# A change to a kernel

A Trainium2 kernel in raw Bass. Each change is traced through the code before it is run; then its result is given, and at the end why.

## The inputs

From the reference program:

~~~python
kernel_name = 'mk_xattn_ffn_d1_seqx_r8_da9ce2'
~~~

The reference program's inputs, by name, type and shape:

~~~text
x: float32 [16, 64, 128]
ctx_1024: float32 [16, 64, 128]
L0_xattn_igate_kernel: float32 [384, 8]
L0_xattn_igate_bias: float32 [8]
L0_xattn_fgate_kernel: float32 [384, 8]
L0_xattn_fgate_bias: float32 [8]
L0_xattn_outnorm_weight: float32 [8, 16]
L0_ffn_g1: float32 [128]
L0_ffn_be1: float32 [128]
L0_ffn_mix_w: float32 [128, 128]
L0_ffn_mix_b: float32 [128]
L0_ffn_g2: float32 [128]
L0_ffn_be2: float32 [128]
L0_ffn_router_w: float32 [128, 8]
L0_ffn_w1: float32 [8, 128, 512]
L0_ffn_b1: float32 [8, 512]
L0_ffn_w2: float32 [8, 512, 128]
L0_ffn_b2: float32 [8, 128]
~~~

## The kernel

This version passes the check below. Parts that the changes do not touch are left out, as marked.

~~~python
from contextlib import ExitStack
import concourse.bass as bass
from concourse import mybir
ALU = mybir.AluOpType
ACT = mybir.ActivationFunctionType
AX = mybir.AxisListType
F32 = mybir.dt.float32
F32R = mybir.dt.float32r
BF16 = mybir.dt.bfloat16
B, S, E, NH = 16, 64, 128, 8
DH = E // NH
NT = B * S // 128
NX, F = 8, 512
FC = F // 128
TOK = B * S
RS_WRITTEN = [0, 1, 2, 4, 5, 7, 8, 9]
W0, W1, W2, W3, W4, W5, W6, W7 = 11, 23, 3, 0, 2, 4, 1, 4
B1_AT, G1_AT, G2_AT, B2_AT, NVEC = 0, NX * FC, NX * FC + 2, NX * FC + 4, NX * FC + 4 + NX
NEG = -1.0e30
LOWEST = -3.0e38
UW = DH + 2
EARLY, LAST = 2, NX * FC - 1
T_BANK, Z_BANK = (4, 3), (5, 2)
ORDER = [jp * (NT // 2) + jh for jh in range(NT // 2) for jp in range(2)]
class Steps:
    def __init__(self, engine, sem):
        self.engine, self.sem, self.n = engine, sem, 0
    def mark(self, instruction):
        instruction.then_inc(self.sem, 1)
        self.n += 1
    def wait(self):
        self.engine.wait_ge(self.sem, self.n)
    def then(self, instruction):
        self.mark(instruction)
        self.wait()
def build(nc, x, ctx_in, ig_k, ig_b, fg_k, fg_b, onorm_w, g1, be1, mix_w, mix_b, g2, be2,
          router_w, w1, b1, w2, b2, out):
    stack = ExitStack()
    with stack:
        def sb(name, shape, dt=F32):
            return stack.enter_context(nc.sbuf_tensor(name, shape, dt))
        def sem(name):
            return stack.enter_context(nc.semaphore(name))
        ident = sb("ident", [128, 128])
        ident_r = sb("ident_r", [128, 128], F32R)
        ident_bf = sb("ident_bf", [128, 128], BF16)
        eye2 = sb("eye2", [128, S])
# ... lines 48 to 55 left out
        zeros = sb("zeros", [128, S])
# ... lines 57 to 63 left out
        k_m = comb_all[:, 4:6].rearrange("p a (j g b t) -> p (a j) g b t", g=2, b=2, t=S)
# ... lines 65 to 71 left out
        vecs = sb("vecs", [NVEC, 128])
        vecs_t = sb("vecs_t", [128, NVEC])
# ... lines 74 to 89 left out
        a_blk = sb("a_blk", [128, 2, NT * NH])
        c_blk = sb("c_blk", [128, 2, NT * NH])
        top_a = sb("top_a", [128, S])
        top_hi = sb("top_hi", [128, S], F32R)
        top_lo = sb("top_lo", [128, S], F32R)
        m_full = sb("m_full", [128, S])
# ... lines 96 to 99 left out
        cmat = sb("cmat", [128, 2, NH, S])
# ... lines 101 to 150 left out
        comb_dram = nc.dram_tensor("comb_dram", (NX, TOK), F32, kind="Internal").ap()
        ps = stack.enter_context(nc.psum_tensor("ps", [128, 8, 512], F32))
        names = (
# ... lines 154 to 158 left out
            "a_k a_q a_v2 a_exp a_ln a_cblk a_em a_dec a_usq a_rs a_nrow a_zn a_nt a_n2 a_rexp a_combt a_h a_hi a_vecs a_id "
            "a_ct t_ctx t_q t_gates t_cs t_at t_ct t_em t_vecs t_l t_qk t_pv t_nrow t_z t_n2 t_router t_combt "
            "t_up t_down t_acc t_fin"
        ).split()
        s = {n: sem(n) for n in names}
        ld_raw = [s["ld_raw0"], s["ld_raw1"]]
        def u_half(half):
            v = ps[:, 4 + 2 * half:6 + 2 * half, 0:2 * NH * UW]
            return v.rearrange("p j (c d) -> p j c d", d=UW)
        blk = (stack.enter_context(nc.Block()))
        xv = x.rearrange("(j b) s (g e) -> b s j g e", b=2, g=2)
        cv = ctx_in.rearrange("(j b) s (g e) -> b s j g e", b=2, g=2)
        x1v = x1.rearrange("p j (g e) -> p j g e", g=2)
        cxv = cx.rearrange("p j (g e) -> p j g e", g=2)
        x2v = x.rearrange("(jp t) s e -> jp s t e", jp=2)
        outv = out.rearrange("(jp t) s e -> jp s t e", jp=2)
        def load_raw(eng, e, slot):
            if isinstance(e, int):
                a, b = w1[e], w2[e]
            else:
                a, b = w1[bass.ds(e, 1), :, :].squeeze(0), w2[bass.ds(e, 1), :, :].squeeze(0)
            eng.dma_start(raw[:, slot, 0:F], a).then_inc(ld_raw[slot], 16)
            eng.dma_start(raw[:, slot, F:2 * F].rearrange("p (c d) -> p c d", c=FC),
                          b.rearrange("(c p) d -> p c d", p=128)).then_inc(ld_raw[slot], 16)
        def q_diag(engine, n, done, own_wait=False):
            j = ORDER[n]
            engine.wait_ge(s["a_q"], j // 4 + 1)
            engine.wait_ge(s["c_small"], 3)
            if n >= 4:
                engine.wait_ge(s["t_qk"], n - 3)
            for rh in range(2):
                rows = slice(64 * rh, 64 * rh + 64)
                for g in range(2):
                    engine.tensor_tensor(qd[rows, n % 4, g], q_t[rows, j, rh ^ g, None, :].to_broadcast([64, 4, S]),
                                         e4[rows, :, None].to_broadcast([64, 4, S]), ALU.mult).then_inc(done, 1)
                if own_wait:
                    engine.wait_ge(done, 4 * (n // 2) + 2 * (rh + 1))
        @blk.sync
        def _(sp):
            sp.dma_start(x1v[0:64], xv[0]).then_inc(s["ld_x"], 16)
            for g in range(2):
                sp.dma_start(x1v[64:128, :, 1 - g], xv[1, :, :, g]).then_inc(s["ld_x"], 16)
            sp.dma_start(cxv[0:64], cv[0]).then_inc(s["ld_ctx"], 16)
            for g in range(2):
                sp.dma_start(cxv[64:128, :, 1 - g], cv[1, :, :, g]).then_inc(s["ld_ctx"], 16)
            for half in range(2):
                for n, kern in ((0, fg_k), (1, ig_k)):
                    sp.dma_start(wg[64 * half:64 * half + 64, :, :, 8 * n:8 * n + 8],
                                 kern.rearrange("(c g r) h -> r c g h", c=3, g=2)).then_inc(s["ld_gate"], 16)
            for n, bias in ((0, fg_b), (1, ig_b)):
                sp.dma_start(gbias[:, 8 * n:8 * n + 8],
                             bias.rearrange("(a h) -> a h", a=1).to_broadcast([128, NH])).then_inc(s["ld_gate"], 16)
            for jp in range(2):
                sp.dma_start(x2[64 * jp:64 * jp + 64], x2v[jp]).then_inc(s["ld_x2"], 16)
            load_raw(sp, 0, 0)
            sp.dma_start(vecs[B1_AT:G1_AT, :], b1.rearrange("e (c f) -> (e c) f", f=128)).then_inc(s["ld_vecs"], 16)
            for n, v in enumerate((g1, be1, g2, be2)):
                sp.dma_start(vecs[G1_AT + n:G1_AT + n + 1, :], v.rearrange("(a n) -> a n", a=1)).then_inc(s["ld_vecs"], 16)
            sp.dma_start(vecs[B2_AT:NVEC, :], b2).then_inc(s["ld_vecs"], 16)
            sp.dma_start(onw[:], onorm_w.rearrange("h d -> (h d)").rearrange("(a n) -> a n", a=1)
                         .to_broadcast([128, E])).then_inc(s["ld_onw"], 16)
            sp.dma_start(mixw[:], mix_w).then_inc(s["ld_mix"], 16)
            sp.dma_start(mixb[:], mix_b.rearrange("(a n) -> a n", a=1)).then_inc(s["ld_mix"], 16)
            sp.dma_start(rw[:], router_w).then_inc(s["ld_rw"], 16)
            load_raw(sp, 1, 1)
            def load_next(e, slot):
                sp.wait_ge(s["v_whi"], e - 1)
                sp.wait_ge(s["p_wlo"], e - 1)
                load_raw(sp, e, slot)
            load_next(2, 0)
            load_next(3, 1)
            sp.wait_ge(s["a_combt"], 2)
            sp.dma_start(comb_dram, comb_t[:]).then_inc(s["comb_out"], 16)
            sp.wait_ge(s["comb_out"], 16)
            for done, e0, n in ((s["comb_first"], 0, 2), (s["comb_rest"], 2, NX - 2)):
                sp.dma_start(comb_all[:, e0:e0 + n, :],
                             comb_dram[e0:e0 + n, :].rearrange("(a e) t -> a e t", a=1)
                             .to_broadcast([128, n, TOK])).then_inc(done, 16)
            with sp.Fori(2, NX // 2) as i:
                for slot in range(2):
                    load_next(2 * i + slot, slot)
            for half in range(2):
                h4 = slice(4 * half, 4 * half + 4)
                sp.wait_ge(s["v_fin"], half + 1)
                for jp in range(2):
                    sp.dma_start(outv[jp, :, h4], fin[64 * jp:64 * jp + 64, h4]).then_inc(s["out_done"], 16)
            sp.wait_ge(s["out_done"], 64)
        @blk.gpsimd
        def _(pool):
# ... lines 248 to 255 left out
            pool.wait_ge(s["c_ident"], 1)
            pool.tensor_tensor(eye2[:], ident[:, 0:S], ident[:, S:128], ALU.add).then_inc(s["c_small"], 1)
            k.then(pool.affine_select(out=tri[:], in_=tri[:], compare_op=ALU.is_ge, fill=0.0, base=0,
                                      pattern=[[1, 128]], channel_multiplier=-1))
# ... lines 260 to 265 left out
            k.then(pool.tensor_scalar(e8[:], e8[:], DH ** -0.5, None, ALU.mult))
            pool.tensor_tensor(e4[:], e8[:, 0:4], e8[:, 4:8], ALU.add).then_inc(s["c_small"], 1)
            pool.affine_select(out=head_of_row[:], in_=head_of_row[:], compare_op=ALU.is_equal, fill=0.0, base=0,
                               pattern=[[-1, NH], [-NH, 16]], channel_multiplier=1).then_inc(s["c_masks"], 1)
# ... lines 270 to 284 left out
                pool.wait_ge(s["c_v2zero"], b + 2)
            def weigh_heads(half):
                pool.wait_ge(s["v_uc"], half + 1)
                pool.tensor_tensor(ucw[:, 4 * half:4 * half + 4], uc[:, half].rearrange("p (t e) -> p t e", e=E),
                                   onw[:, None, :].to_broadcast([128, 4, E]), ALU.mult).then_inc(s["p_ucw"], 1)
            def first_norm(half):
                pool.wait_ge(s["v_mr1"], half + 1)
                for i in range(4):
                    pool.tensor_scalar(y0[:, 4 * half + i], x_mid[:, 4 * half + i], r1[:, half, 0, i:i + 1],
                                       mr1[:, half, 0, i:i + 1], ALU.mult, ALU.add).then_inc(s["p_y0"], 1)
            def w_low(e, slot):
                pool.wait_ge(s["v_whi"], e + 1)
                pool.tensor_tensor(w_lo[:, slot, :], raw[:, slot, :], w_hi[:, slot, :].bitcast(F32), ALU.subtract
                                   ).then_inc(s["p_wlo"], 1)
            q_diag(pool, 1, s["p_qd"], own_wait=True)
            q_diag(pool, 3, s["p_qd"], own_wait=True)
            q_diag(pool, 5, s["p_qd"], own_wait=True)
            w_low(0, 0)
            q_diag(pool, 7, s["p_qd"], own_wait=True)
            pool.wait_ge(s["ld_onw"], 16)
            weigh_heads(0)
            w_low(1, 1)
            weigh_heads(1)
            first_norm(0)
            first_norm(1)
            with pool.Fori(1, NX // 2) as i:
                for slot in range(2):
                    w_low(2 * i + slot, slot)
        @blk.scalar
        def _(act):
            act.preload_act_table_set("natural_log_exp_and_others")
            act.wait_ge(s["c_ident"], 1)
            act.activation(ident_r[:], ident[:], ACT.Copy).then_inc(s["a_id"], 1)
            act.activation(ident_bf[:], ident[:], ACT.Copy).then_inc(s["a_id"], 1)
            def rsqrt_guess(u, k, n):
                act.wait_ge(s["v_rs"], RS_WRITTEN[k])
                act.activation(rs_ln[:, u, 0:n], rs_in[:, u, 0:n], ACT.Ln).then_inc(s["a_rs"], 1)
                act.wait_ge(s["a_rs"], 2 * k - 1)
                act.activation(rs_0[:, u, 0:n], rs_ln[:, u, 0:n], ACT.Exp, scale=-0.5).then_inc(s["a_rs"], 1)
            rsqrt_guess(0, 1, NT)
            for a in range(2):
                act.wait_ge(s["t_ctx"], 4 * (a + 1))
                act.activation(c_t[:, 4 * a:4 * a + 4].rearrange("p j b t -> p (j b t)"), ps[:, 2 + a, :],
                               ACT.Copy).then_inc(s["a_ct"], 1)
            for a in range(2):
                act.wait_ge(s["t_q"], 4 * (a + 1))
                act.activation(q_t[:, 4 * a:4 * a + 4].rearrange("p j b t -> p (j b t)"), ps[:, a, :],
                               ACT.Copy).then_inc(s["a_q"], 1)
            act.wait_ge(s["c_kzero"], 1)
            kv = k_m.rearrange("p (a j) g b t -> p a j g b t", a=2)
            pv = ps[:, 2:4, :].rearrange("p a (j b t) -> p a j b t", j=4, b=2)
            for a in range(2):
                for rh in range(2):
                    for b in range(2):
                        act.activation(kv[64 * rh:64 * rh + 64, a, :, rh ^ b, b, :],
                                       pv[64 * rh:64 * rh + 64, a, :, b, :], ACT.Copy).then_inc(s["a_k"], 1)
            act.wait_ge(s["v_absf"], 1)
            act.activation(ef[:], absf[:], ACT.Exp, scale=-1.0).then_inc(s["a_exp"], 1)
            act.wait_ge(s["a_exp"], 1)
            act.activation(lnf[:], ef[:], ACT.Ln, bias=1.0).then_inc(s["a_ln"], 1)
            act.wait_ge(s["c_v2zero"], 3)
            cb = cx.rearrange("p j (g h d) -> p j g h d", g=2, h=4)
            act.activation(v2[0:64, :, :, 0, 0:DH], cx[0:64].rearrange("p j (h d) -> p j h d", h=NH),
                           ACT.Copy).then_inc(s["a_v2"], 1)
            act.wait_ge(s["t_cs"], 1)
            act.wait_ge(s["v_a"], 2)
            act.wait_ge(s["c_blkzero"], 2)
            for b in range(2):
                act.activation(c_blk[64 * b:64 * b + 64, b, :], ps[64 * b:64 * b + 64, 5, 0:64],
                               ACT.Copy).then_inc(s["a_cblk"], 1)
            act.wait_ge(s["t_vecs"], 1)
            act.activation(vecs_t[:], ps[:, 7, 256:256 + NVEC], ACT.Copy).then_inc(s["a_vecs"], 1)
            for g in range(2):
                act.activation(v2[64:128, :, 4 * g:4 * g + 4, 1, 0:DH], cb[64:128, :, 1 - g],
                               ACT.Copy).then_inc(s["a_v2"], 1)
            act.wait_ge(s["c_pick"], 1)
            act.activation(pick_r[:], pick[:], ACT.Copy).then_inc(s["a_id"], 1)
            def decay(j):
                act.wait_ge(s["t_l"], j + 1)
                if j >= 2:
                    act.wait_ge(s["v_c"], j - 1)
                act.activation(dec[:, j % 2, :], ps[:, j % 2, :], ACT.Exp).then_inc(s["a_dec"], 1)
            def centred_squares(half):
                act.wait_ge(s["v_uc"], half + 1)
                act.activation(usq[:, half, :], uc[:, half, :], ACT.Square).then_inc(s["a_usq"], 1)
            def centre_first(out, src, bias, scale, sem_a):
                for i in range(4):
                    act.activation(out[:, i], src[:, i], ACT.Identity, bias=bias[:, i:i + 1],
                                   scale=scale[:, i:i + 1]).then_inc(sem_a, 1)
            def affine_t(half, out, col, sem_t, sem_a):
                act.wait_ge(sem_t, 4 * (half + 1))
                act.activation(out[:, 512 * half:512 * half + 512], ps[:, T_BANK[half], :], ACT.Identity,
                               bias=vecs_t[:, col + 1:col + 2], scale=vecs_t[:, col:col + 1]).then_inc(sem_a, 1)
            for n in range(NT):
                if n == 6:
                    rsqrt_guess(1, 2, 32)
                decay(n)
                if n == 0:
                    act.wait_ge(s["t_em"], 2)
                    act.activation(em[:].rearrange("p jh b h -> p b jh h"),
                                   ps[:, 6, 128:192].rearrange("p (b jh h) -> p b jh h", b=2, h=NH),
                                   ACT.Exp, scale=-1.0).then_inc(s["a_em"], 1)
                if n == 5:
                    centred_squares(0)
            rsqrt_guess(3, 3, 8)
            centred_squares(1)
            rsqrt_guess(2, 4, 32)
            act.wait_ge(s["v_mr1"], 1)
            centre_first(nrow, x_mid, mr1[:, 0, 1], r1[:, 0, 1], s["a_nrow"])
            affine_t(0, n_t, G1_AT, s["t_nrow"], s["a_nt"])
            rsqrt_guess(4, 5, 8)
            affine_t(1, n_t, G1_AT, s["t_nrow"], s["a_nt"])
            rsqrt_guess(5, 6, 4)
            act.wait_ge(s["v_mr2"], 1)
            centre_first(zn, ps[:, Z_BANK[0], :].rearrange("p (i e) -> p i e", e=E), mr2[:], r2[:, 0:4], s["a_zn"])
            rsqrt_guess(6, 7, 4)
# ... lines 401 to 443 left out
        def _(dve):
            k = Steps(dve, s["v_chain"])
            dve.memset(zeros[:], 0.0).then_inc(s["v_small"], 1)
            for e in range(NX):
                m = dve.memset(rank[:, e:e + 1], float(NX - e))
            m.then_inc(s["v_small"], 1)
            dve.memset(ones_row[:], 1.0).then_inc(s["v_small"], 1)
            dve.memset(k_m, 0.0).then_inc(s["c_kzero"], 1)
            dve.memset(a_blk[:], 0.0).then_inc(s["c_blkzero"], 1)
            dve.memset(c_blk[:], 0.0).then_inc(s["c_blkzero"], 1)
            dve.wait_ge(s["ld_x"], 48)
            for j in range(NT):
                dve.bn_stats(stats[:, j], x1[:, j]).then_inc(s["v_stats"], 1)
            for j in range(NT):
                dve.wait_ge(s["v_stats"], j + 1)
                dve.bn_aggr(mv[:, j], stats[:, j]).then_inc(s["v_stats"], 1)
            def rsqrt_begin(u, n, mark=True):
                k.mark(dve.tensor_scalar(rs_h[:, u, 0:n], rs_in[:, u, 0:n], -0.5, None, ALU.mult))
            def rsqrt_end(u, n, guess, dst, times=None):
                dve.wait_ge(s["a_rs"], 2 * guess)
                r0 = rs_0[:, u, 0:n]
                k.mark(dve.tensor_tensor(rs_t[:, u, 0:n], r0, r0, ALU.mult))
                if times is not None:
                    k.mark(dve.tensor_tensor(rs_q[:, u, 0:n], r0, times, ALU.mult))
                    r0 = rs_q[:, u, 0:n]
                k.wait()
                k.then(dve.tensor_tensor(rs_h[:, u, 0:n], rs_t[:, u, 0:n], rs_h[:, u, 0:n], ALU.mult))
                dve.scalar_tensor_tensor(out=dst, in0=rs_h[:, u, 0:n], scalar=1.5, in1=r0, op0=ALU.add,
                                         op1=ALU.mult).then_inc(s["v_newton"], 1)
            dve.wait_ge(s["v_stats"], 2 * NT)
            dve.tensor_scalar(rs_in[:, 0, 0:NT], mv[:, :, 1], 1e-5, None, ALU.add).then_inc(s["v_rs"], 1)
            dve.wait_ge(s["v_rs"], 1)
            rsqrt_begin(0, NT)
# ... lines 477 to 481 left out
            dve.wait_ge(s["ld_gate"], 96)
            dve.tensor_tensor(wc[0:64], wg[0:64, 1], wg[0:64, 2], ALU.add).then_inc(s["v_wc"], 1)
            for b in range(2):
                dve.tensor_tensor(wc[64:128, b], wg[64:128, 1, 1 - b], wg[64:128, 2, 1 - b], ALU.add
# ... lines 486 to 490 left out
            dve.tensor_reduce(vsum[:].rearrange("p j h -> p (j h)"), cx.rearrange("p j (h d) -> p (j h) d", d=DH),
                              axis=AX.X, op=ALU.add).then_inc(s["v_vsum"], 1)
            q_diag(dve, 0, s["v_qd"])
            dve.wait_ge(s["t_gates"], NT)
            dve.tensor_tensor(gates[:], ps[:, 4, 0:128].rearrange("p (j g) -> p j g", g=16),
                              gbias[:, None, :].to_broadcast([128, NT, 16]), ALU.add).then_inc(s["v_gates"], 1)
            dve.wait_ge(s["v_gates"], 1)
            dve.scalar_tensor_tensor(out=absf[:], in0=gates[:, :, 0:8], scalar=-1.0, in1=gates[:, :, 0:8],
                                     op0=ALU.mult, op1=ALU.max).then_inc(s["v_absf"], 1)
            dve.wait_ge(s["v_vsum"], 1)
            dve.wait_ge(s["c_v2zero"], 3)
# ... lines 502 to 509 left out
            dve.wait_ge(s["c_masks"], 3)
            dve.tensor_reduce(h8[:], head_of_row[:], axis=AX.X, op=ALU.add).then_inc(s["v_h8"], 1)
            dve.wait_ge(s["t_cs"], 1)
            for b in range(2):
                rows = slice(64 * b, 64 * b + 64)
                dve.tensor_tensor(a_blk[rows, b].rearrange("p (j h) -> p j h", h=NH), gates[rows, :, 8:16],
                                  ps[rows, 5, 0:64].rearrange("p (j h) -> p j h", h=NH), ALU.subtract
                                  ).then_inc(s["v_a"], 1)
            dve.wait_ge(s["v_a"], 2)
            for b in range(2):
                rows = slice(64 * b, 64 * b + 64)
                dve.tensor_copy(a_hi[rows, :], a_blk[rows, b]).then_inc(s["v_ahl"], 1)
            dve.wait_ge(s["v_ahl"], 2)
            for b in range(2):
                rows = slice(64 * b, 64 * b + 64)
                dve.tensor_tensor(a_lo[rows, :], a_blk[rows, b], a_hi[rows, :].bitcast(F32), ALU.subtract
                                  ).then_inc(s["v_ahl"], 1)
            dve.wait_ge(s["t_at"], 1)
            dve.tensor_tensor_scan(out=top_a[:], data0=zeros[:], data1=ps[:, 6, 0:64], initial=LOWEST,
                                   op0=ALU.add, op1=ALU.max).then_inc(s["v_scan"], 1)
            dve.wait_ge(s["v_scan"], 1)
            k.then(dve.tensor_copy(top_hi[:], top_a[:]))
            k.then(dve.tensor_tensor(top_lo[:], top_a[:], top_hi[:].bitcast(F32), ALU.subtract))
            dve.wait_ge(s["v_h8"], 1)
            for src, dst in ((top_hi, topx_hi), (top_lo, topx_lo)):
                dve.scalar_tensor_tensor(out=dst[:], in0=src[:, None, :].bitcast(F32).to_broadcast([128, NH, S]),
                                         scalar=-1.0, in1=h8[:, :, None].to_broadcast([128, NH, S]),
                                         op0=ALU.mult, op1=ALU.mult).then_inc(s["v_topx"], 1)
            dve.wait_ge(s["t_ct"], 1)
            dve.tensor_tensor(m_full[:], ps[:, 7, 0:64], top_a[:], ALU.add).then_inc(s["v_m"], 1)
            def weigh(j):
                dve.wait_ge(s["t_qk"], j + 1)
                dve.wait_ge(s["a_dec"], j + 1)
                if j >= 2:
                    dve.wait_ge(s["t_pv"], j - 1)
                dve.tensor_tensor(cmat[:, j % 2].rearrange("p h s -> p (h s)"), ps[:, 2 + j % 2, :],
                                  dec[:, j % 2, :], ALU.mult).then_inc(s["v_c"], 1)
            def w_high(e, slot):
                if not (isinstance(e, int) and e < 2):
                    dve.wait_ge(s["t_down"], FC * e - FC)
                dve.tensor_scalar(b1_now[:, slot, :], vecs_t[:, bass.ds(FC * e, FC)], 1.0, None, ALU.mult
                                  ).then_inc(s["v_b1"], 1)
                dve.wait_ge(ld_raw[slot], e_loaded(e, slot))
                dve.tensor_scalar(w_hi[:, slot, :], raw[:, slot, :], 1.0, None, ALU.mult).then_inc(s["v_whi"], 1)
            def e_loaded(e, slot):
                return (e - slot) * 16 + 32
            def heads_centre(half):
                u = u_half(half)
                sums = u[:, :, :, DH]
                v = lambda t: t[:, half].rearrange("p (j c) -> p j c", j=2)
                dve.wait_ge(s["t_pv"], 4 * (half + 1))
# ... lines 561 to 563 left out
                k.then(dve.scalar_tensor_tensor(out=v(t1), in0=sums, scalar=-1.0, in1=emv,
                                                op0=ALU.mult, op1=ALU.max))
                k.mark(dve.tensor_tensor(v(nrm), sums, v(t1), ALU.max))
                ucv = uc[:, half].rearrange("p (j c d) -> p j c d", j=2, d=DH)
                dve.tensor_tensor(ucv, u[:, :, :, 0:DH], v(hmean)[:, :, :, None].to_broadcast([128, 2, 16, DH]),
# ... lines 569 to 573 left out
            def heads_norm(half, guess):
                u = 1 + half
                dve.wait_ge(s["v_uc"], half + 1)
                dve.wait_ge(s["a_usq"], half + 1)
                k.then(dve.tensor_reduce(v16[:, half], usq[:, half].rearrange("p (c d) -> p c d", d=DH), axis=AX.X,
                                         op=ALU.add))
                k.then(dve.tensor_tensor(hv[:, half], v16[:, half], rn2[:, half], ALU.mult))
                dve.tensor_scalar(rs_in[:, u, :], hv[:, half], 1.0 / DH, 1e-6, ALU.mult, ALU.add
                                  ).then_inc(s["v_rs"], 1)
                dve.wait_ge(s["v_rs"], RS_WRITTEN[guess])
                rsqrt_begin(u, 32)
            def heads_scale(half, guess):
                rsqrt_end(1 + half, 32, guess, hf[:, half], rn[:, half])
                dve.wait_ge(s["v_newton"], guess)
                dve.wait_ge(s["p_ucw"], half + 1)
                h4 = slice(4 * half, 4 * half + 4)
                k.mark(dve.tensor_tensor(att[:, h4].rearrange("p t (h d) -> p (t h) d", d=DH),
                                         ucw[:, h4].rearrange("p t (h d) -> p (t h) d", d=DH),
                                         hf[:, half, :, None].to_broadcast([128, 32, DH]), ALU.mult))
            def heads_add(half):
                h4 = slice(4 * half, 4 * half + 4)
                dve.wait_ge(s["ld_x2"], 32)
                k.wait()
                k.then(dve.tensor_tensor(x_mid[:, h4], att[:, h4], x2[:, h4], ALU.add))
            def tile_stats(half, st, out, src, sem_v):
                for i in range(4):
                    dve.bn_stats(st[:, 4 * half + i], src[:, i]).then_inc(sem_v, 1)
                for i in range(4):
                    t = 4 * half + i
                    dve.wait_ge(sem_v, 8 * half + i + 1)
                    dve.bn_aggr(out[:, t], st[:, t]).then_inc(sem_v, 1)
                dve.wait_ge(sem_v, 8 * half + 8)
            def norms_stats(half, guess):
                h4, u = slice(4 * half, 4 * half + 4), 3 + half
                tile_stats(half, st1, mv1, x_mid[:, h4], s["v_mv1"])
                dve.tensor_scalar(rs_in[:, u, 0:4], mv1[:, h4, 1], 1e-5, None, ALU.add).then_inc(s["v_rs"], 1)
                dve.tensor_scalar(rs_in[:, u, 4:8], mv1[:, h4, 1], 1.0 + 1e-5, 1e-10, ALU.mult, ALU.add
                                  ).then_inc(s["v_rs"], 1)
                dve.wait_ge(s["v_rs"], RS_WRITTEN[guess])
                rsqrt_begin(u, 8)
            def norms_out(half, guess):
                rsqrt_end(3 + half, 8, guess, r1[:, half].rearrange("p a t -> p (a t)"))
                dve.wait_ge(s["v_newton"], guess)
                m = mv1[:, None, 4 * half:4 * half + 4, 0].to_broadcast([128, 2, 4])
                dve.scalar_tensor_tensor(out=mr1[:, half], in0=m, scalar=-1.0, in1=r1[:, half],
                                         op0=ALU.mult, op1=ALU.mult).then_inc(s["v_mr1"], 1)
                if half == 1:
                    for i in range(4):
                        t = 4 * half + i
                        dve.tensor_scalar(nrow[:, t], x_mid[:, t], mv1[:, t, 0:1], r1[:, half, 1, i:i + 1],
                                          ALU.subtract, ALU.mult).then_inc(s["v_nrow"], 1)
            def z_of(half):
                return ps[:, Z_BANK[half], :].rearrange("p (i e) -> p i e", e=E)
            def mixed_stats(half, guess):
                h4, u = slice(4 * half, 4 * half + 4), 5 + half
                dve.wait_ge(s["t_z"], half + 1)
                tile_stats(half, st2, mv2, z_of(half), s["v_mv2"])
                dve.tensor_scalar(rs_in[:, u, 0:4], mv2[:, h4, 1], 1e-5, None, ALU.add).then_inc(s["v_rs"], 1)
                dve.wait_ge(s["v_rs"], RS_WRITTEN[guess])
                rsqrt_begin(u, 4)
            def mixed_out(half, guess):
                h4 = slice(4 * half, 4 * half + 4)
                rsqrt_end(5 + half, 4, guess, r2[:, h4])
                dve.wait_ge(s["v_newton"], guess)
                if half == 0:
                    dve.scalar_tensor_tensor(out=mr2[:], in0=mv2[:, h4, 0], scalar=-1.0, in1=r2[:, h4],
                                             op0=ALU.mult, op1=ALU.mult).then_inc(s["v_mr2"], 1)
                    return
                for t in range(4 * half, 4 * half + 4):
                    dve.tensor_scalar(zn[:, t], z_of(half)[:, t - 4], mv2[:, t, 0:1], r2[:, t:t + 1],
                                      ALU.subtract, ALU.mult).then_inc(s["v_zn"], 1)
            def residual(half):
                h4 = slice(4 * half, 4 * half + 4)
                if half == 0:
                    dve.wait_ge(s["a_zn"], 4)
                dve.tensor_tensor(base[:, h4], z_of(half), x_mid[:, h4], ALU.add).then_inc(s["v_base"], 1)
            def low_n2(half):
                cols = slice(512 * half, 512 * half + 512)
                dve.wait_ge(s["a_n2"], 2 * (half + 1))
                dve.tensor_tensor(n2_lo[:, cols], n2[:, cols], n2_hi[:, cols].bitcast(F32), ALU.subtract
                                  ).then_inc(s["v_n2lo"], 1)
            q_diag(dve, 2, s["v_qd"])
            dve.wait_ge(s["ld_mix"], 32)
            dve.wait_ge(s["c_ident"], 1)
            dve.tensor_tensor(mixw[:], mixw[:], ident[:], ALU.add).then_inc(s["v_mixw"], 1)
            weigh(0)
            weigh(1)
            q_diag(dve, 4, s["v_qd"])
            dve.wait_ge(s["a_vecs"], 1)
            w_high(0, 0)
            weigh(2)
            w_high(1, 1)
            weigh(3)
            q_diag(dve, 6, s["v_qd"])
            weigh(4)
            heads_centre(0)
            weigh(5)
# ... lines 671 to 690 left out
            def h_low(g_base, g):
                n = g_base + g
                dve.wait_ge(s["a_hi"], n + 1)
                if not (isinstance(g_base, int) and n < 4):
                    dve.wait_ge(s["t_down"], n - 3)
                dve.tensor_tensor(h_lo[:, g % 4, :], h_f[:, g % 2, :], h_hi[:, g % 4, :].bitcast(F32),
                                  ALU.subtract).then_inc(s["v_lo"], 1)
            logits = ps[:, 6, 0:64].rearrange("p (t e) -> p t e", e=NX)
            wide = lambda n: rsm[:, n, :, None].to_broadcast([128, NT, NX])
            dve.wait_ge(s["t_router"], NT)
            dve.tensor_reduce(rsm[:, 0], logits, axis=AX.X, op=ALU.max).then_inc(s["v_rt"], 1)
            dve.wait_ge(s["v_rt"], 1)
            dve.tensor_tensor(rt[:, 0], logits, wide(0), ALU.subtract).then_inc(s["v_rt"], 1)
# ... lines 704 to 709 left out
            def first_largest(prob, mx, same, ranked, best, onehot):
                k.then(dve.tensor_reduce(rsm[:, mx], rt[:, prob], axis=AX.X, op=ALU.max))
                k.then(dve.tensor_tensor(rt[:, same], rt[:, prob], wide(mx), ALU.is_equal))
                k.then(dve.tensor_tensor(rt[:, ranked], rt[:, same], rank_b, ALU.mult))
                k.then(dve.tensor_reduce(rsm[:, best], rt[:, ranked], axis=AX.X, op=ALU.max))
                k.then(dve.tensor_tensor(rt[:, onehot], rt[:, ranked], wide(best), ALU.is_equal))
# ... lines 716 to 722 left out
            def weigh_y(e, slot, dst=part):
                bank = 6 - 2 * slot
                dve.wait_ge(s["t_down"], 4 * e + 4)
                if dst is part:
                    dve.wait_ge(s["v_comb_e"], 2 * e)
                dve.scalar_tensor_tensor(out=dst, in0=ps[:, bank:bank + 2, :].rearrange("p a n -> p (a n)"),
                                         scalar=vecs_t[:, bass.ds(B2_AT + e, 1)],
                                         in1=comb_all[:, bass.ds(e, 1), :].squeeze(1), op0=ALU.add, op1=ALU.mult
                                         ).then_inc(s["v_comb_e"], 1 if dst is part else 2)
            def add_y(e):
                dve.wait_ge(s["v_comb_e"], 2 * e + 1)
                dve.tensor_tensor(acc, part, acc, ALU.add).then_inc(s["v_comb_e"], 1)
            for g in range(1, 5):
                h_low(0, g)
# ... lines 737 to 770 left out
            def base_add(half):
                h4 = slice(4 * half, 4 * half + 4)
                dve.wait_ge(s["v_base"], 2 + half)
                dve.wait_ge(s["t_acc"], half + 1)
                dve.tensor_tensor(base[:, h4], ps[:, 6 + half, :].rearrange("p (t e) -> p t e", e=E), base[:, h4],
                                  ALU.add).then_inc(s["v_base"], 1)
            def result(half):
                h4 = slice(4 * half, 4 * half + 4)
                dve.wait_ge(s["v_base"], 3 + half)
                dve.wait_ge(s["t_fin"], half + 1)
                dve.tensor_tensor(fin[:, h4], ps[:, half, :].rearrange("p (t e) -> p t e", e=E), base[:, h4],
                                  ALU.add).then_inc(s["v_fin"], 1)
            base_add(0)
            dve.wait_ge(s["v_comb_e"], 2 * NX - 2)
# ... lines 785 to 795 left out
        def _(pe):
            def keep_busy(n, bank):
                for _ in range(n):
                    pe.matmul(ps[:, bank, :], ident_bf[:], ident_bf[:, None, :].to_broadcast([128, 4, 128]),
                              start=True, stop=True)
# ... lines 801 to 807 left out
            for j in range(NT):
                pe.wait_ge(s["v_q"], j + 1)
                pe.transpose(ps[:, j // 4, 128 * (j % 4):128 * (j % 4) + 128], qn[:, j], ident[:]
                             ).then_inc(s["t_q"], 1)
            def gate_part(rows, w, j, first):
                for b in range(2):
                    m = pe.matmul(ps[64 * b:64 * b + 64, 4, 16 * j:16 * j + 16], rows[:, j, b], w[:, b],
                                  start=first and j == 0, stop=True, skip_group_check=True)
                return m
            pe.wait_ge(s["v_wc"], 3)
            for j in range(NT):
                if j % 4 == 0:
                    pe.wait_ge(s["a_ct"], j // 4 + 1)
                gate_part(c_t, wc, j, True)
            pe.wait_ge(s["v_wq"], 3)
            for j in range(NT):
                if j % 4 == 0:
                    pe.wait_ge(s["a_q"], j // 4 + 1)
                gate_part(q_t, wq, j, False).then_inc(s["t_gates"], 1)
            def scores(n):
                j = ORDER[n]
                pe.wait_ge(s["p_qd"] if n % 2 else s["v_qd"], 4 * (n // 2 + 1))
                if n >= 2:
                    pe.wait_ge(s["v_c"], n - 1)
                for g in range(2):
                    m = pe.matmul(ps[:, 2 + n % 2, 256 * g:256 * g + 256], k_m[:, j, g].rearrange("p b t -> p (b t)"),
                                  qd[:, n % 4, g].rearrange("p h s -> p (h s)"), start=True, stop=True)
                m.then_inc(s["t_qk"], 1)
            def log_decay(n):
                j = ORDER[n]
                o = ps[:, n % 2, :]
                if n >= 2:
                    pe.wait_ge(s["a_dec"], n - 1)
                pk = pick_r[:, j].rearrange("p b t -> p (b t)")
                wide_a = lambda t: t[:, NH * j:NH * j + NH, None].to_broadcast([128, NH, S])
                pe.matmul(o, ident_r[:], wide_a(a_hi), start=True, stop=False)
                pe.matmul(o, ident_r[:], wide_a(a_lo), start=False, stop=False)
                pe.matmul(o, ident_bf[:], later_bf[:, None, :].to_broadcast([128, NH, S]), start=False, stop=False)
                if n == 0:
                    pe.wait_ge(s["v_topx"], 2)
                pe.matmul(o, pk, topx_hi[:].rearrange("p h s -> p (h s)"), start=False, stop=False)
                pe.matmul(o, pk, topx_lo[:].rearrange("p h s -> p (h s)"), start=False, stop=True
                          ).then_inc(s["t_l"], 1)
            def values(n):
                j = ORDER[n]
                jp, jh = j // 4, j % 4
                pe.wait_ge(s["v_c"], n + 1)
                for h in range(NH):
                    o = ps[64 * jp:64 * jp + 64, 4 + jh, 0:2 * NH * UW].rearrange(
                        "p (b h d) -> p b h d", b=2, h=NH)[:, :, h, :]
                    m = pe.matmul(o, cmat[:, n % 2, h], v2[:, j, h], start=True, stop=True)
                m.then_inc(s["t_pv"], 1)
            pe.wait_ge(s["a_k"], 8)
            scores(0)
            pe.wait_ge(s["v_logf"], 1)
            pe.wait_ge(s["c_small"], 3)
            pe.matmul(ps[:, 5, 0:64], tri[:], logf[:].rearrange("p j h -> p (j h)"), start=True, stop=True
                      ).then_inc(s["t_cs"], 1)
            pe.wait_ge(s["ld_vecs"], 96)
            pe.transpose(ps[:, 7, 256:256 + NVEC], vecs[:], ident[0:NVEC, 0:NVEC]).then_inc(s["t_vecs"], 1)
            pe.wait_ge(s["v_a"], 2)
            pe.matmul(ps[:, 6, 0:64], a_blk[:].rearrange("p b c -> p (b c)"), eye2[:], start=True, stop=True
                      ).then_inc(s["t_at"], 1)
            pe.wait_ge(s["a_cblk"], 2)
            pe.wait_ge(s["a_vecs"], 1)
            pe.matmul(ps[:, 7, 0:64], c_blk[:].rearrange("p b c -> p (b c)"), eye2[:], start=True, stop=True
                      ).then_inc(s["t_ct"], 1)
            scores(1)
            pe.wait_ge(s["v_ahl"], 4)
            pe.wait_ge(s["a_id"], 3)
            pe.wait_ge(s["c_masks"], 3)
            log_decay(0)
            pe.wait_ge(s["v_m"], 1)
            iv = ident[:].rearrange("p (b jp jh h) -> p jp b jh h", b=2, jh=4, jp=2)
            for jp in range(2):
                pe.matmul(ps[64 * jp:64 * jp + 64, 6, 128:192], m_full[:], iv[:, jp], start=True, stop=True
                          ).then_inc(s["t_em"], 1)
            log_decay(1)
            pe.wait_ge(s["a_v2"], 3)
            pe.wait_ge(s["v_vsum"], 4)
            for j in range(NT):
                if j == 4:
                    pe.wait_ge(s["a_em"], 1)
                values(j)
                if j + 2 < NT:
                    scores(j + 2)
                    log_decay(j + 2)
            def token_tile(t):
                return slice(128 * (t % 4), 128 * (t % 4) + 128)
            def transpose_tiles(half, src, sem_src, sem_t, between=0):
                for i in range(4):
                    pe.wait_ge(sem_src, i + 1)
                    pe.transpose(ps[:, T_BANK[half], token_tile(i)], src[:, 4 * half + i], ident[:]
                                 ).then_inc(sem_t, 1)
                    keep_busy(between, 1)
            def mix(half):
                o = ps[:, Z_BANK[half], :]
                pe.matmul(o, ones_row[:], mixb[:, None, :].to_broadcast([1, 4, E]), start=True, stop=False,
                          skip_group_check=True)
                pe.wait_ge(s["a_nt"], half + 1)
                for t in range(4 * half, 4 * half + 4):
                    pe.matmul(o[:, token_tile(t)], n_t[:, 128 * t:128 * t + 128], mixw[:], start=False, stop=True,
                              skip_group_check=True)
            def add_y0(half):
                pe.wait_ge(s["p_y0"], 4 * (half + 1))
                pe.matmul(ps[:, Z_BANK[half], :], ident[:], y0[:, 4 * half:4 * half + 4].rearrange("p t e -> p (t e)"),
                          start=False, stop=True, skip_group_check=True).then_inc(s["t_z"], 1)
            def route(half):
                pe.wait_ge(s["a_n2"], 2 * half + 1)
                for t in range(4 * half, 4 * half + 4):
                    pe.matmul(ps[:, 6, NX * t:NX * t + NX], n2[:, 128 * t:128 * t + 128], rw[:], start=True,
                              stop=True).then_inc(s["t_router"], 1)
            pe.wait_ge(s["v_uc"], 1)
            pe.wait_ge(s["v_mixw"], 1)
            pe.wait_ge(s["a_dec"], NT)
            pe.wait_ge(s["v_c"], NT)
            keep_busy(W1, 1)
            transpose_tiles(0, nrow, s["a_nrow"], s["t_nrow"], between=1)
# ... lines 926 to 990 left out
            def combine_t():
                pe.wait_ge(s["a_hi"], EARLY + 1)
                pe.wait_ge(s["v_comb"], 1)
                for t in range(NT):
                    pe.transpose(ps[0:NX, 4 + t // 4, token_tile(t)], comb[:, t], ident[:]).then_inc(s["t_combt"], 1)
            def turn(g_base, g):
                if isinstance(g_base, int) and (g_base + g + 2 > LAST or g_base + g + 2 == EARLY):
# ... lines 998 to 1006 left out
                elif g % FC == 0 and not (isinstance(g_base, int) and g_base + g == 0):
                    if isinstance(g_base, int):
                        done = 2 * ((g_base + g) // FC - 2) + 1
                    else:
                        done = 4 * expert_pair + 2 * (g // FC) - 3
                    pe.wait_ge(s["v_comb_e"], done)
                down(g_base, g)
            for g in range(8):
# ... lines 1015 to 1017 left out
            with pe.Fori(1, NX // 2 - 1) as expert_pair:
                for g in range(8):
                    turn(8 * expert_pair, g)
            def to_tokens(src, half, bank, done):
                for t in range(4 * half, 4 * half + 4):
                    m = pe.transpose(ps[:, bank, token_tile(t)], src[:, 128 * t:128 * t + 128], ident[:])
                m.then_inc(done, 1)
            for g in range(7):
                turn(NX * FC - 8, g)
# ... lines 1027 to 1033 left out
INPUTS = ["x", "ctx_1024", "L0_xattn_igate_kernel", "L0_xattn_igate_bias", "L0_xattn_fgate_kernel",
# ... lines 1035 to 1037 left out
def kernel(**inputs):
# ... lines 1039 to 1043 left out
    for name in INPUTS:
        a = np.ascontiguousarray(inputs[name])
        arrays[f"in_{name}"] = a
        args.append(nc.dram_tensor(f"in_{name}", a.shape, mybir.dt.from_np(a.dtype), kind="ExternalInput").ap())
    out = nc.dram_tensor("out", (B, S, E), F32, kind="ExternalOutput").ap()
# ... lines 1049 to 1052 left out
~~~

## The check

Each version is built for the chip and then run in the instruction-level simulator with its race detector on. The run must end, and the outputs must be finite and agree with the reference within bounds. A version can fail by a data race, a semaphore race, a deadlock, NaN or inf, wrong values, a read of memory that it has not written, or a refusal by the build. The simulator fills memory that was never written with NaN and refuses most reads of bytes that still belong to an earlier tile. The race detector takes semaphore waits and drains, with what follows from them, as order. Queue order serves between TensorE's matmuls and transposes, except in the row-tile case below; on another engine it does not order a compute instruction's write after an earlier compute instruction's read, whatever the distance. It also counts as data races, when nothing orders them, two engines on one PSUM bank and 32-partition quadrant, reads included; two matmuls from different row tiles of one tiling mode into one bank and quadrant; and two Pool instructions in which different Q7 cores both read or both write the same 16 partitions, the cores being counted from each operand's start partition. A wait on an engine's compute instruction covers its earlier compute instructions. Most reads of SBUF or PSUM bytes last written under another tensor's name are refused, padding included.

## Change 1, to the kernel above

~~~diff
--- before.py
+++ after.py
@@ -15,10 +15,13 @@
 TOK = B * S
 RS_WRITTEN = [0, 1, 2, 4, 5, 7, 8, 9]
 W0, W1, W2, W3, W4, W5, W6, W7 = 11, 23, 3, 0, 2, 4, 1, 4
+P0, P1 = 1, 2
 B1_AT, G1_AT, G2_AT, B2_AT, NVEC = 0, NX * FC, NX * FC + 2, NX * FC + 4, NX * FC + 4 + NX
 NEG = -1.0e30
 LOWEST = -3.0e38
 UW = DH + 2
+SCORE_BANK = (2, 3, 6, 7, 2, 3, 6, 7)
+BY_POOL = (1, 2, 3, 5, 7)
 EARLY, LAST = 2, NX * FC - 1
 T_BANK, Z_BANK = (4, 3), (5, 2)
 ORDER = [jp * (NT // 2) + jh for jh in range(NT // 2) for jp in range(2)]
@@ -180,6 +183,8 @@
             eng.dma_start(raw[:, slot, 0:F], a).then_inc(ld_raw[slot], 16)
             eng.dma_start(raw[:, slot, F:2 * F].rearrange("p (c d) -> p c d", c=FC),
                           b.rearrange("(c p) d -> p c d", p=128)).then_inc(ld_raw[slot], 16)
+        def spread_before(n):
+            return sum((m in BY_POOL) == (n in BY_POOL) for m in range(n))
         def q_diag(engine, n, done, own_wait=False):
             j = ORDER[n]
             engine.wait_ge(s["a_q"], j // 4 + 1)
@@ -192,7 +197,7 @@
                     engine.tensor_tensor(qd[rows, n % 4, g], q_t[rows, j, rh ^ g, None, :].to_broadcast([64, 4, S]),
                                          e4[rows, :, None].to_broadcast([64, 4, S]), ALU.mult).then_inc(done, 1)
                 if own_wait:
-                    engine.wait_ge(done, 4 * (n // 2) + 2 * (rh + 1))
+                    engine.wait_ge(done, 4 * spread_before(n) + 2 * (rh + 1))
         @blk.sync
         def _(sp):
             sp.dma_start(x1v[0:64], xv[0]).then_inc(s["ld_x"], 16)
@@ -297,6 +302,7 @@
                 pool.tensor_tensor(w_lo[:, slot, :], raw[:, slot, :], w_hi[:, slot, :].bitcast(F32), ALU.subtract
                                    ).then_inc(s["p_wlo"], 1)
             q_diag(pool, 1, s["p_qd"], own_wait=True)
+            q_diag(pool, 2, s["p_qd"], own_wait=True)
             q_diag(pool, 3, s["p_qd"], own_wait=True)
             q_diag(pool, 5, s["p_qd"], own_wait=True)
             w_low(0, 0)
@@ -353,7 +359,7 @@
                 act.activation(c_blk[64 * b:64 * b + 64, b, :], ps[64 * b:64 * b + 64, 5, 0:64],
                                ACT.Copy).then_inc(s["a_cblk"], 1)
             act.wait_ge(s["t_vecs"], 1)
-            act.activation(vecs_t[:], ps[:, 7, 256:256 + NVEC], ACT.Copy).then_inc(s["a_vecs"], 1)
+            act.activation(vecs_t[:], ps[:, 1, 256:256 + NVEC], ACT.Copy).then_inc(s["a_vecs"], 1)
             for g in range(2):
                 act.activation(v2[64:128, :, 4 * g:4 * g + 4, 1, 0:DH], cb[64:128, :, 1 - g],
                                ACT.Copy).then_inc(s["a_v2"], 1)
@@ -382,7 +388,7 @@
                 if n == 0:
                     act.wait_ge(s["t_em"], 2)
                     act.activation(em[:].rearrange("p jh b h -> p b jh h"),
-                                   ps[:, 6, 128:192].rearrange("p (b jh h) -> p b jh h", b=2, h=NH),
+                                   ps[:, 5, 64:128].rearrange("p (b jh h) -> p b jh h", b=2, h=NH),
                                    ACT.Exp, scale=-1.0).then_inc(s["a_em"], 1)
                 if n == 5:
                     centred_squares(0)
@@ -525,7 +531,7 @@
                 dve.tensor_tensor(a_lo[rows, :], a_blk[rows, b], a_hi[rows, :].bitcast(F32), ALU.subtract
                                   ).then_inc(s["v_ahl"], 1)
             dve.wait_ge(s["t_at"], 1)
-            dve.tensor_tensor_scan(out=top_a[:], data0=zeros[:], data1=ps[:, 6, 0:64], initial=LOWEST,
+            dve.tensor_tensor_scan(out=top_a[:], data0=zeros[:], data1=ps[:, 0, 0:64], initial=LOWEST,
                                    op0=ALU.add, op1=ALU.max).then_inc(s["v_scan"], 1)
             dve.wait_ge(s["v_scan"], 1)
             k.then(dve.tensor_copy(top_hi[:], top_a[:]))
@@ -536,13 +542,13 @@
                                          scalar=-1.0, in1=h8[:, :, None].to_broadcast([128, NH, S]),
                                          op0=ALU.mult, op1=ALU.mult).then_inc(s["v_topx"], 1)
             dve.wait_ge(s["t_ct"], 1)
-            dve.tensor_tensor(m_full[:], ps[:, 7, 0:64], top_a[:], ALU.add).then_inc(s["v_m"], 1)
+            dve.tensor_tensor(m_full[:], ps[:, 1, 0:64], top_a[:], ALU.add).then_inc(s["v_m"], 1)
             def weigh(j):
                 dve.wait_ge(s["t_qk"], j + 1)
                 dve.wait_ge(s["a_dec"], j + 1)
                 if j >= 2:
                     dve.wait_ge(s["t_pv"], j - 1)
-                dve.tensor_tensor(cmat[:, j % 2].rearrange("p h s -> p (h s)"), ps[:, 2 + j % 2, :],
+                dve.tensor_tensor(cmat[:, j % 2].rearrange("p h s -> p (h s)"), ps[:, SCORE_BANK[j], :],
                                   dec[:, j % 2, :], ALU.mult).then_inc(s["v_c"], 1)
             def w_high(e, slot):
                 if not (isinstance(e, int) and e < 2):
@@ -652,7 +658,6 @@
                 dve.wait_ge(s["a_n2"], 2 * (half + 1))
                 dve.tensor_tensor(n2_lo[:, cols], n2[:, cols], n2_hi[:, cols].bitcast(F32), ALU.subtract
                                   ).then_inc(s["v_n2lo"], 1)
-            q_diag(dve, 2, s["v_qd"])
             dve.wait_ge(s["ld_mix"], 32)
             dve.wait_ge(s["c_ident"], 1)
             dve.tensor_tensor(mixw[:], mixw[:], ident[:], ALU.add).then_inc(s["v_mixw"], 1)
@@ -826,11 +831,12 @@
                 gate_part(q_t, wq, j, False).then_inc(s["t_gates"], 1)
             def scores(n):
                 j = ORDER[n]
-                pe.wait_ge(s["p_qd"] if n % 2 else s["v_qd"], 4 * (n // 2 + 1))
-                if n >= 2:
-                    pe.wait_ge(s["v_c"], n - 1)
+                pe.wait_ge(s["p_qd"] if n in BY_POOL else s["v_qd"], 4 * (spread_before(n) + 1))
+                bank = SCORE_BANK[n]
+                if bank in SCORE_BANK[:n]:
+                    pe.wait_ge(s["v_c"], max(m for m in range(n) if SCORE_BANK[m] == bank) + 1)
                 for g in range(2):
-                    m = pe.matmul(ps[:, 2 + n % 2, 256 * g:256 * g + 256], k_m[:, j, g].rearrange("p b t -> p (b t)"),
+                    m = pe.matmul(ps[:, bank, 256 * g:256 * g + 256], k_m[:, j, g].rearrange("p b t -> p (b t)"),
                                   qd[:, n % 4, g].rearrange("p h s -> p (h s)"), start=True, stop=True)
                 m.then_inc(s["t_qk"], 1)
             def log_decay(n):
@@ -859,39 +865,45 @@
                 m.then_inc(s["t_pv"], 1)
             pe.wait_ge(s["a_k"], 8)
             scores(0)
+            keep_busy(P0, 7)
             pe.wait_ge(s["v_logf"], 1)
             pe.wait_ge(s["c_small"], 3)
             pe.matmul(ps[:, 5, 0:64], tri[:], logf[:].rearrange("p j h -> p (j h)"), start=True, stop=True
                       ).then_inc(s["t_cs"], 1)
+            keep_busy(P1, 7)
             pe.wait_ge(s["ld_vecs"], 96)
-            pe.transpose(ps[:, 7, 256:256 + NVEC], vecs[:], ident[0:NVEC, 0:NVEC]).then_inc(s["t_vecs"], 1)
+            pe.transpose(ps[:, 1, 256:256 + NVEC], vecs[:], ident[0:NVEC, 0:NVEC]).then_inc(s["t_vecs"], 1)
             pe.wait_ge(s["v_a"], 2)
-            pe.matmul(ps[:, 6, 0:64], a_blk[:].rearrange("p b c -> p (b c)"), eye2[:], start=True, stop=True
+            pe.matmul(ps[:, 0, 0:64], a_blk[:].rearrange("p b c -> p (b c)"), eye2[:], start=True, stop=True
                       ).then_inc(s["t_at"], 1)
             pe.wait_ge(s["a_cblk"], 2)
             pe.wait_ge(s["a_vecs"], 1)
-            pe.matmul(ps[:, 7, 0:64], c_blk[:].rearrange("p b c -> p (b c)"), eye2[:], start=True, stop=True
+            pe.matmul(ps[:, 1, 0:64], c_blk[:].rearrange("p b c -> p (b c)"), eye2[:], start=True, stop=True
                       ).then_inc(s["t_ct"], 1)
             scores(1)
+            scores(2)
             pe.wait_ge(s["v_ahl"], 4)
             pe.wait_ge(s["a_id"], 3)
             pe.wait_ge(s["c_masks"], 3)
+            pe.wait_ge(s["v_scan"], 1)
             log_decay(0)
             pe.wait_ge(s["v_m"], 1)
             iv = ident[:].rearrange("p (b jp jh h) -> p jp b jh h", b=2, jh=4, jp=2)
             for jp in range(2):
-                pe.matmul(ps[64 * jp:64 * jp + 64, 6, 128:192], m_full[:], iv[:, jp], start=True, stop=True
+                pe.matmul(ps[64 * jp:64 * jp + 64, 5, 64:128], m_full[:], iv[:, jp], start=True, stop=True
                           ).then_inc(s["t_em"], 1)
             log_decay(1)
+            scores(3)
             pe.wait_ge(s["a_v2"], 3)
             pe.wait_ge(s["v_vsum"], 4)
-            for j in range(NT):
-                if j == 4:
+            for n in range(NT):
+                if n == 2:
                     pe.wait_ge(s["a_em"], 1)
-                values(j)
-                if j + 2 < NT:
-                    scores(j + 2)
-                    log_decay(j + 2)
+                values(n)
+                if n + 4 < NT:
+                    scores(n + 4)
+                if n + 2 < NT:
+                    log_decay(n + 2)
             def token_tile(t):
                 return slice(128 * (t % 4), 128 * (t % 4) + 128)
             def transpose_tiles(half, src, sem_src, sem_t, between=0):
~~~

### Trace

1. The diff, in order.
- Constants: P0, P1, SCORE_BANK = (2,3,6,7,2,3,6,7) and BY_POOL = (1,2,3,5,7).
- `spread_before(n)` counts earlier spreads on the same engine. It sets q_diag's `own_wait` target and the `scores` wait.
- Pool gains `q_diag(pool, 2, ...)`; VectorE loses `q_diag(dve, 2, ...)`.
- The bias transpose moves from bank 7 to bank 1 (256:300), with its ScalarE read.
- The em result moves from bank 6 (128:192) to bank 5 (64:128), with its read.
- The top_a source moves from bank 6 to bank 0, and the c_blk product from bank 7 to bank 1, each with its VectorE read.
- `weigh(j)` reads `SCORE_BANK[j]`; `scores(n)` writes it and waits on the last user of that bank.
- TensorE: keep_busy into bank 7, `scores(2)` early, a v_scan wait, `scores(3)` after log_decay(1), then a loop of values(n), scores(n+4), log_decay(n+2), with the a_em wait at n == 2.

2. Spread counts. On Pool, n = 1,2,3,5,7 gives spread_before 0,1,2,3,4. On VectorE, n = 0,4,6 gives 0,1,2. Each spread makes four increments, so `scores(7)` waits p_qd >= 20, and Pool makes exactly 5*4 = 20. `scores(6)` waits v_qd >= 12, and VectorE makes 12. In the own_wait, n = 7, rh = 1 gives 16+4 = 20. The counts agree.

3. The removed VectorE spread carried waits on a_q >= 1 and c_small >= 3. `q_diag(dve, 0, ...)` already made both: ORDER[0] = 0, so `j // 4 + 1` is 1. The new Pool spread makes its own waits. Its operands are all SBUF (qd, q_t, e4), so GpSimd's lack of a PSUM port does not matter. Each call uses one row range for output and inputs, and `own_wait` follows each range.

4. qd slots: slot n % 4 is rewritten at n+4. q_diag(4) waits t_qk >= 1, and q_diag(6) waits t_qk >= 3, which means scores(2) is complete. These waits cover the old reads.

5. Does moving a result into bank 0 or 1 collide? Bank 0's q_t read by ScalarE is covered by `pe.wait_ge(s["a_q"], j // 4 + 1)` in the gate loop, which reaches 2 and so covers bank 1 too. log_decay(0) overwrites bank 0 after `pe.wait_ge(s["v_scan"], 1)`. The c_blk product enters bank 1 after a_vecs >= 1, and log_decay(1) follows v_m >= 1. Every reader is waited for.

6. Bank 5: the em matmuls write 64:128 after a_cblk >= 2 and v_a >= 2, so both readers of columns 0:64 have finished. `first_mm` there clears bits and not data. values(2) is the first values call into bank 5, and it follows `if n == 2: pe.wait_ge(s["a_em"], 1)`. Moving that wait from 4 to 2 matches the new bank.

7. keep_busy into bank 7: writes by one engine in queue order, with data that nobody reads. Whether another engine used bank 7 before that lies partly in the omitted lines around 801-807, so this stays open.

8. Can the reordered loop deadlock? At n = 0: values(0), scores(4) with v_c >= 1 and v_qd >= 8, then log_decay(2). VectorE runs weigh(0), weigh(1), q_diag(4), and none of these needs log_decay(2). At n = 2: values(2) needs v_c >= 3; weigh(2) needs a_dec >= 3 from log_decay(2), issued at n = 0. scores(6) needs v_c >= 3 and q_diag(6), which follows weigh(3); weigh(3) needs log_decay(3), issued at n = 1. log_decay(4) comes after scores(6), but weigh(4) stands behind q_diag(6) on VectorE, so there is no cycle. At n = 3, scores(7) needs v_c >= 4 and Pool's q_diag(7), which follows w_low(0, 0); w_high(0, 0) precedes weigh(2). No cycle appears.

9. Where do `values` write? ORDER = 0,4,1,5,2,6,3,7. `values(n)` takes `jp, jh = j // 4, j % 4` and writes bank `4 + jh`, columns 0:288 (2*8*18), partitions 64*jp onward. So n = 0,1 use bank 4; n = 2,3 bank 5; n = 4,5 bank 6; n = 6,7 bank 7. The score banks now include 6 and 7. Is each score block there read before values lands?

10. First use: scores(2) in bank 6 is read by weigh(2). values(4) waits `v_c >= 5`, so weigh(2) is long done. The same holds for scores(3) in bank 7 against values(6), which waits v_c >= 7. The first use is ordered.

11. Second use: scores(6) is issued at loop trip n = 2 and writes all 512 columns of bank 6. At trip 4, values(4) with j = 2, jp = 0, jh = 2 writes bank 6, partitions 0:64, columns 0:288. It waits only `v_c >= 5`, that is weigh(4). The reader weigh(6) makes `dve.wait_ge(s["t_pv"], j - 1)`, which is t_pv >= 5: values(4) must finish first. The scores for partitions 0:64, columns 0:288 are therefore overwritten before weigh(6) reads them, on every schedule. The result would be finite but wrong.

12. Then values(5), with j = 6, jp = 1, jh = 2, writes bank 6, partitions 64:128, after v_c >= 6, that is weigh(5). weigh(6) reads all 128 partitions of bank 6 after t_qk >= 7, a_dec >= 7 and t_pv >= 5. Does any of these order the pair? log_decay(6), which feeds a_dec 7, is issued before values(5); t_pv 5 is values(4). Nothing makes weigh(6) wait for values(5), and values(5) does not wait for v_c 7. A TensorE write and a VectorE read of the same bank and quadrants stand unordered, over the same bytes too. The Trainium skill's PSUM page says that the hardware does not arbitrate such a pair but raises a collision error.

13. Bank 7 repeats it. scores(7) is read by weigh(7) after t_pv >= 6 (values(5)), while values(6) writes bank 7, partitions 0:64, after v_c >= 7 (weigh(6)). These two are unordered as well. Had scores(6) and scores(7) landed outside banks 6 and 7, neither pair would meet.

14. Weighing: steps 2 to 6 close, and step 8 finds no deadlock in the printed waits. The lost scores of step 11 are certain but show only when outputs are compared. The unordered pair of step 12 exists whatever the timing, since no semaphore chain links values(5) and weigh(6), and the race detector meets it during the run. The forecast is a data race in PSUM bank 6, with bank 7 next and wrong values behind it.

Verdict before the run: it fails with a data race (chance of passing: 3 in 100).

### Result

The version failed with a data race.

~~~text
PsumBankConflict: PSUM bank conflict (core 0): DVE READ(ps) and the earlier PE WRITE(ps) both use PSUM bank 6, partitions 64-95, and nothing orders them: the earlier instruction is PE instruction #167 and engine DVE is only synchronized with PE instructions through #159.
Prior Instruction I-1374 :  PE Matmult out=[dt.float32@ps_set+265342:[[4096, 64], [144, 2], [1, 18]]] in=[dt.float32@v2_set+1980:[[2304, 128], [1, 36]], dt.float32@cmat_set+960:[[1024, 128], [1, 64]]] start_tensor_calc=True stop_tensor_calc=True tile_size=(128, 64) tile_position=(0, 64)  update:S[t_pv]++1
Current Instruction I-725 : DVE TensorTensor wait:S[t_pv]>=5 out=[dt.float32@cmat_set:[[1024, 128], [1, 512]]] in=[dt.float32@ps_set+3072:[[4096, 128], [1, 512]], dt.float32@dec_set:[[1024, 128], [1, 512]]] op=AluOpType.mult  update:S[v_c]++1
~~~

## Trying a fix

Step 12 found it: PE instruction #167 is head 7 of `values(5)`, bank 6, partitions 64-127; DVE's read is `weigh(6)`, synchronized only through #159, the end of `log_decay(6)`. Steps 11 and 13 share the cure: scores 6 and 7 need banks 2 and 3, issued after `values(4)` and `values(5)`.

~~~diff
--- before.py
+++ after.py
@@ -21,5 +21,5 @@
 LOWEST = -3.0e38
 UW = DH + 2
-SCORE_BANK = (2, 3, 6, 7, 2, 3, 6, 7)
+SCORE_BANK = (2, 3, 6, 7, 2, 3, 2, 3)
 BY_POOL = (1, 2, 3, 5, 7)
 EARLY, LAST = 2, NX * FC - 1
@@ -901,6 +901,8 @@
                     pe.wait_ge(s["a_em"], 1)
                 values(n)
-                if n + 4 < NT:
+                if n < 2:
                     scores(n + 4)
+                elif 4 <= n < 6:
+                    scores(n + 2)
                 if n + 2 < NT:
                     log_decay(n + 2)
~~~

Banks 6 and 7 now hold only scores 2 and 3, read before `values(4)` and `values(6)`. `scores(6)` waits v_c >= 5 and `scores(7)` v_c >= 6, counts that the preceding `values` calls already require. Changing banks alone would deadlock: `scores(6)` at trip 2 would wait for weigh(4), whose `log_decay(4)` comes later. The remaining risk is another conflict hidden behind this one in left-out lines; it looks small. Chance of passing: 88 in 100.

The patched version passed the check.

The run bears out the forecast, on the simulator only; the patched version was not run on a chip. The patch cures the fault. It gives up the four-step lead of `scores(6)` and `scores(7)`, back to two; scores 2 to 5 keep theirs. The try's "need" is too strong about the place of the calls: with the new banks, `log_decay(n + 2)` ahead of `scores(n + 4)` would, by the printed waits, also avoid the deadlock and keep the four-step lead in call order. That order was not run.

## Why change 1 failed

Two engines in one PSUM bank and quadrant must be ordered by a semaphore chain: the check states this and the PSUM page gives its ground. A wait that covers the reader of a bank's earlier block need not cover the reader of its later one.

A chip would meet the fault too: lost scores, and a possible `PSUM_COLLISION`. The original kernel was protected by scoring only in banks 2 and 3, which `values` never writes.

The trace in hindsight. The forecast was right, and step 12 decided it, naming the reported pair. The counts of steps 2 and 9 hold: 20 Pool increments, 12 VectorE increments, 288 columns.

Step 11's lost scores and step 13's pair in bank 7 were not reported by the run, but follow from the code; the patched version has neither, since scores 6 and 7 leave those banks. Step 7 rested on left-out lines. The patched version keeps `keep_busy` in bank 7, the results moved to banks 0, 1 and 5, and the spread counts, so the simulator accepts them.

To carry over. When blocks are spread over more PSUM banks, list for every use of a bank the other accesses to the same quadrants of it, and check that each is ordered either before the block is written or after the block's last reader.
